# A change to a kernel

A Trainium2 kernel in raw Bass. Each change is traced through the code before it is run; then its result is given, and at the end why.

## The inputs

The reference program's inputs, by name, type and shape:

~~~text
x: float32 [1250, 512]
src: int32 [40000]
dst: int32 [40000]
edge_attr_20: float32 [40000, 20]
edge_attr_3: float32 [40000, 3]
edge_weight: float32 [40000]
L0_gnn_W1: float32 [512, 512]
L0_gnn_b1: float32 [512]
L0_gnn_W2: float32 [512, 512]
L0_gnn_b2: float32 [512]
L1_gnn_W_self1: float32 [512, 512]
L1_gnn_W_neigh1: float32 [512, 512]
L1_gnn_b1: float32 [512]
L1_gnn_W_self2: float32 [512, 512]
L1_gnn_W_neigh2: float32 [512, 512]
L1_gnn_b2: float32 [512]
L2_gnn_W: float32 [512, 512]
L2_gnn_bias: float32 [512]
L3_gnn_W_in2f_s: float32 [128, 128]
L3_gnn_W_in2f_v: float32 [128, 128]
L3_gnn_Wf1: float32 [20, 128]
L3_gnn_bf1: float32 [128]
L3_gnn_Wf2: float32 [128, 768]
L3_gnn_bf2: float32 [768]
L3_gnn_W1_s: float32 [256, 128]
L3_gnn_W1_v: float32 [256, 128]
L3_gnn_W2_s: float32 [128, 128]
L3_gnn_W2_v: float32 [128, 128]
~~~

## The kernel

This version passes the check below. Parts that the changes do not touch are left out, as marked.

~~~python
import math
from contextlib import ExitStack
import numpy as np
import concourse.bass as bass
from concourse import mybir
P = 128
N, D, E = 1250, 512, 40000
NT = (N + P - 1) // P
TAIL = N - (NT - 1) * P
KT = D // P
PIECES = [(0, 512), (512, 512), (1024, N - 1024)]
EP, EJ = 125, 320
PARTS = 2
PJ = EJ // PARTS
LJ = 32
SRC = PARTS
BUCKETS = [NT * NT] * PARTS + [NT]
COL0 = [h * PJ for h in range(PARTS)] + [0]
COLS = [PJ] * PARTS + [EJ]
QUANT_LOG2 = [7] * PARTS + [9]
LOTS_PER_BANK = [4] * PARTS + [16]
AB = 4
PART_CHUNKS = 2 * AB * math.ceil((E // PARTS + NT * NT * (P - 1)) // P / (2 * AB))
PAIR_CHUNKS = PARTS * PART_CHUNKS
GROUP = 4
GROUPS = (E + NT * (GROUP * P - 1)) // (GROUP * P)
GROUPS += GROUPS % 2
SRC_CHUNKS = GROUPS * GROUP
CHUNKS = [PART_CHUNKS] * PARTS + [SRC_CHUNKS]
SLOTS = [PART_CHUNKS] * PARTS + [GROUPS]
PAIR_COLS, SRC_COLS = 4, 32
STAGED = 4
BURST = 8
FILL = 44
assert SRC_CHUNKS % FILL == 0
C_ONE, C_Y, C_R, C_SRC, C_DST = 20, 21, 24, 25, 26
ATT = 21
SIDE = C_DST - ATT
PRODUCTS = 6
AW_COLS = (NT - 1) * N + NT * P
MSG = 8 * P
Y0 = float(1.0 / np.sqrt(4.0 * np.pi))
Y1_SCALE = float(np.sqrt(3.0 / (4.0 * np.pi)))
EPS = 1e-5
STAGES = [("l0_xT", NT), ("l0_up", NT), ("l0_agg", 12), ("l0_down", NT),
          ("l1_xT", NT), ("deg", 3), ("l1a_agg", 12), ("l1a_out", NT),
          ("l1b_xT", NT), ("l1b_agg", 12), ("l1b_out", NT),
          ("l2_xT", NT), ("l2_h", NT), ("l2_agg", NT), ("l3_xT", NT), ("l3_z", NT)]
NB = 8
def build(nc, x, src, dst, edge_attr_20, edge_attr_3, edge_weight,
          l0_w1, l0_b1, l0_w2, l0_b2, l1_ws1, l1_wn1, l1_b1, l1_ws2, l1_wn2, l1_b2,
          l2_w, l2_b, w_in_s, w_in_v, wf1, bf1, wf2, bf2, w1_s, w1_v, w2_s, w2_v, out):
    f32, bf16, i32, u32 = mybir.dt.float32, mybir.dt.bfloat16, mybir.dt.int32, mybir.dt.uint32
    ALU, ACT, AX = mybir.AluOpType, mybir.ActivationFunctionType, mybir.AxisListType
    ds = bass.ds
    pair_tables = [nc.dram_tensor(f"pair_table{h}", [P * PART_CHUNKS, PAIR_COLS], f32, kind="Internal").ap() for h in range(PARTS)]
    src_table = nc.dram_tensor("src_table", [P * SRC_CHUNKS, SRC_COLS], f32, kind="Internal").ap()
    records = nc.dram_tensor("records", [EP, EJ * SRC_COLS], f32, kind="Internal").ap()
    z_table = nc.dram_tensor("z_table", [N, D], f32, kind="Internal").ap()
    ctx = ExitStack()
    with ctx:
        def sb(name, shape, dt=f32):
            return ctx.enter_context(nc.sbuf_tensor(name, shape, dt))
        def sem(name):
            return ctx.enter_context(nc.semaphore(name))
        adj_t = sb("adj_t", [P, 2 * AW_COLS])
        adj = adj_t[:, :].rearrange("p (k n) -> p k n", k=2)
        dense = sb("dense", [P, NT * D + 2 * KT * N])
        xb = dense[:, 0:NT * D].rearrange("p (t n) -> p t n", t=NT)
        T1 = dense[:, NT * D:NT * D + KT * N].rearrange("p (k n) -> p k n", k=KT)
        T2 = dense[:, NT * D + KT * N:NT * D + 2 * KT * N].rearrange("p (k n) -> p k n", k=KT)
        xa_t = sb("xa", [P, NT * D])
        xa = xa_t[:, :].rearrange("p (t n) -> p t n", t=NT)
        wring = sb("wring", [P, 2, KT, D])
        shared = sb("shared", [P, N + D])
        PAIR_AT = 7168
        pair_sb = dense[:, PAIR_AT:PAIR_AT + PAIR_CHUNKS * PAIR_COLS].rearrange("p (h c) -> p h c", h=PARTS)
        rdeg = shared[:, 0:N]
        bias_sb = shared[:, N:N + D]
        iota = sb("iota", [P, P])
        ident = sb("ident", [P, P])
        onesb = sb("onesb", [P, P], bf16)
        trib = sb("trib", [P, P], bf16)
        tri2 = sb("tri2", [LJ, 2 * LJ], bf16)
        ident2 = sb("ident2", [2 * LJ, LJ], bf16)
        iotab = sb("iotab", [P, P], bf16)
        window = sb("window", [P, 2 * LJ], bf16)
        ones_f = sb("ones_f", [P, P])
        pcol = sb("pcol", [P, 1])
        ybuf = sb("ybuf", [P, D])
        pair_rows = dense[:, 14592:14592 + EJ].bitcast(i32)
        src_rows = sb("src_rows", [P, EJ], i32)[:, :]
        pair_offs = ybuf[0:1, 0:PAIR_CHUNKS].bitcast(i32)
        src_offs = sb("src_offs", [1, P], i32)[:, :]
        rows_i = [pair_rows[:, h * PJ:(h + 1) * PJ] for h in range(PARTS)] + [src_rows]
        offs = [pair_offs[:, h * PART_CHUNKS:(h + 1) * PART_CHUNKS] for h in range(PARTS)] + [src_offs]
        b1col = sb("b1col", [P, KT])
        lnt = sb("lnt", [P, 12])
        at = [0]
        def carve(parts, n, dt=f32):
            words = n if dt != bf16 else (n + 1) // 2
            v = adj_t[0:parts, at[0]:at[0] + words]
            at[0] += words
            return v if dt == f32 else v.bitcast(dt)
        ind = [carve(EP, COLS[k] * BUCKETS[k], bf16).rearrange("p (j b) -> p j b", b=BUCKETS[k]) for k in range(PARTS + 1)]
        src_i, dst_i, tmp_i, tmp2_i = [carve(EP, EJ, i32) for _ in range(4)]
        src_tile, dst_tile, tmp_f, weight_f = [carve(EP, EJ) for _ in range(4)]
        pair_key = carve(EP, EJ)
        keys = [pair_key[:, h * PJ:(h + 1) * PJ] for h in range(PARTS)] + [src_tile]
        pos_f = carve(EP, EJ)
        sq = ind[1][:, :, :].rearrange("p a b -> p (a b)")[:, 0:2 * 3 * EJ].bitcast(f32).rearrange("p (j i) -> p j i", i=3)
        xyz = carve(EP, 3 * EJ).rearrange("p (j i) -> p j i", i=3)
        prod_w = max(LOTS_PER_BANK[k] * BUCKETS[k] for k in range(PARTS + 1))
        prod = [dense[0:EP, 13952:13952 + prod_w], carve(EP, prod_w)]
        cnt_col = prod[1][0:LJ, 0:COLS[SRC] // LJ * NT]
        cnt_w = [COLS[k] // LJ * BUCKETS[k] for k in range(PARTS + 1)]
        zeros_w = carve(P, max(cnt_w), bf16)
        cnt_sb = [carve(LJ, w, bf16) for w in cnt_w]
        rest_i = carve(P, max(cnt_w), i32)
        base_i = carve(P, max(cnt_w), i32)
        base_parts = carve(P, max(cnt_w), bf16)
        nch_i, end_c, start_c, step_w, cmp_w, nch_f = [carve(P, BUCKETS[0], i32 if k == 0 else f32) for k in range(6)]
        offcol = carve(P, 4)
        chunk_no = carve(P, 4)
        fill = dense[:, 12928:12928 + PART_CHUNKS * PAIR_COLS]
        assert at[0] <= 2 * AW_COLS
        rec0 = dense[0:EP, 0:EJ * SRC_COLS].rearrange("p (j w) -> p j w", w=SRC_COLS)
        pair_rec = dense[0:EP, EJ * SRC_COLS:EJ * (SRC_COLS + PAIR_COLS)].rearrange("p (j w) -> p j w", w=PAIR_COLS)
        attr_half = wring[0:EP, :, :, :].rearrange("p a b c -> p (a b c)")[:, 0:EJ // 2 * 20].rearrange("p (j w) -> p j w", w=20)
        fill32 = dense[:, EJ * (SRC_COLS + PAIR_COLS):EJ * (SRC_COLS + PAIR_COLS) + FILL * SRC_COLS].rearrange("p (c w) -> p c w", w=SRC_COLS)
        st_idx = sb("st_idx", [P, 2, STAGED], i32)
        st_rec = sb("st_rec", [P, 2, 4 * SRC_COLS])
        sel_b = dense[:, 0:2 * AB * P].bitcast(bf16).rearrange("p (c k n) -> p c k n", k=2, n=P)
        sel_f = dense[:, 2 * AB * P:6 * AB * P].rearrange("p (c k n) -> p c k n", k=2, n=P)
        assert KT * N <= PJ * BUCKETS[0] // 2
        xT0 = adj_t[:, 0:KT * N].rearrange("p (k n) -> p k n", k=KT)
        at[0] = 0
        agg = carve(P, NT * MSG)
        zg = carve(P, 2 * GROUP * D).rearrange("p (s c n) -> p s c n", s=2, c=GROUP)
        recg = carve(P, 2 * GROUP * SRC_COLS).rearrange("p (s c w) -> p s c w", s=2, c=GROUP)
        side = carve(P, 2 * GROUP * SIDE).rearrange("p (s c w) -> p s c w", s=2, c=GROUP)
        dsti = carve(P, 2 * GROUP, i32).rearrange("p (s c) -> p s c", s=2)
        msg = carve(P, GROUP * (MSG + P)).rearrange("p (c n) -> p c n", c=GROUP)
        hT = carve(P, 2 * D).rearrange("p (s n) -> p s n", s=2)
        att = carve(P, 2 * GROUP * PRODUCTS * ATT, bf16).rearrange("p (s c k w) -> p s c k w", s=2, c=GROUP, k=PRODUCTS)
        att_rest = carve(P, GROUP * ATT).rearrange("p (c w) -> p c w", c=GROUP)
        fT = carve(PRODUCTS * ATT, 2 * D, bf16).rearrange("p (s n) -> p s n", s=2)
        identb = carve(P, P, bf16)
        sp = carve(P, D)
        vy = carve(P, GROUP * P).rearrange("p (c n) -> p c n", c=GROUP)
        oh = carve(P, GROUP * P).rearrange("p (c n) -> p c n", c=GROUP)
        aT = carve(P, 2 * MSG).rearrange("p (s m n) -> p s m n", s=2, m=8)
        svT = T1[:, 1, 0:2 * D].rearrange("p (s n) -> p s n", s=2)
        assert at[0] <= 2 * AW_COLS
        wl = wring[:, :, :, :].rearrange("p a b c -> p (a b c)")
        wl_at = [0]
        def wcarve(parts, n, dt=f32):
            words = n if dt != bf16 else n // 2
            v = wl[0:parts, wl_at[0]:wl_at[0] + words]
            wl_at[0] += words
            return v if dt == f32 else v.bitcast(dt)
        in_w = wcarve(P, 2 * P).rearrange("p (k n) -> p k n", k=2)
        w1s = wcarve(P, 2 * P).rearrange("p (k n) -> p k n", k=2)
# ... lines 164 to 177 left out
        ps = [ctx.enter_context(nc.psum_tensor(f"ps{i}", [P, 512], f32)) for i in range(6)]
        ps67 = ctx.enter_context(nc.psum_tensor("ps67", [P, 1024], f32))
        bank = [ps[i][:, :] for i in range(6)] + [ps67[:, 0:512], ps67[:, 512:1024]]
# ... lines 181 to 205 left out
        pair_in = [sem(f"pair_in{h}") for h in range(PARTS)]
# ... lines 207 to 213 left out
        sel_ready = sem("sel_ready")
        selw_ready = sem("selw_ready")
        blk_done, blk_added = sem("blk_done"), sem("blk_added")
# ... lines 217 to 237 left out
        def wait_alone(eng, s, value):
            eng.wait_ge(s, value).then_inc(tick, 1)
        class Chain:
            def __init__(self, eng, s):
                self.eng, self.s, self.n = eng, s, 0
            def __call__(self, ins):
                self.n += 1
                ins.then_inc(self.s, 1)
                self.eng.wait_ge(self.s, self.n)
# ... lines 247 to 252 left out
        def rows_of(t):
            return P if t < NT - 1 else TAIL
        PAIR_SCATTERED = 16 * PJ // 2
        SRC_SCATTERED = 16 * EJ // 2
        AB_IT = PAIR_CHUNKS // (2 * AB)
        PART_IT = AB_IT // PARTS
# ... lines 259 to 262 left out
        def _(sp_eng):
# ... lines 264 to 279 left out
            sp_eng.dma_start(xa[0:TAIL, NT - 1, :], x[(NT - 1) * P:N, :]).then_inc(x_in, 16)
            sp_eng.dma_start(b1col[:, :], l0_b1.rearrange("(m p) -> p m", p=P), allow_slow_non_contiguous=True).then_inc(b1_in, 16)
            ring = [(l0_w1, None), (l0_w2, None), (l1_ws1, "l0_agg"), (l1_wn1, "l0_down"),
                    (l1_ws2, "l1a_out"), (l1_wn2, "l1a_out"), (l2_w, "l1b_out")]
            sp_eng.wait_ge(attr_used, 2)
            biases = {1: (l0_b2, None), 3: (l1_b1, "l0_down"), 5: (l1_b2, "l1a_out"), 6: (l2_b, "l1b_out")}
            for q, (w, after) in enumerate(ring):
# ... lines 287 to 289 left out
                if q == 1:
# ... lines 291 to 293 left out
                    for h in range(PARTS):
                        for k in range(2):
                            sp_eng.wait_ge(pair_scat[h][k], PAIR_SCATTERED)
                        sp_eng.dma_start(pair_sb[:, h, :], pair_tables[h].rearrange("(p c) w -> p (c w)", p=P)).then_inc(pair_in[h], 16)
                    sp_eng.wait_ge(blk_added, PAIR_CHUNKS)
                    sp_eng.dma_start(xb[:, 0:NT - 1, :], x[0:(NT - 1) * P, :].rearrange("(t p) n -> p t n", p=P)).then_inc(x_again, 16)
                    sp_eng.dma_start(xb[0:TAIL, NT - 1, :], x[(NT - 1) * P:N, :]).then_inc(x_again, 16)
# ... lines 301 to 316 left out
            def load_group(i, s):
                g = 2 * i + s
                if not isinstance(i, int) or i > 0:
                    wait_alone(sp_eng, att_step, 4 * (g - 1))
                    wait_alone(sp_eng, side_ready, g - 1)
                    wait_alone(sp_eng, dsti_ready, g - 1)
                sp_eng.dma_start(recg[:, s, :, :].rearrange("p c w -> p (c w)"),
                                 tsrc[:, ds(g * (GROUP * SRC_COLS), GROUP * SRC_COLS)]).then_inc(rec_in[s], 16)
            for k in range(2):
                sp_eng.wait_ge(src_scat[k], SRC_SCATTERED)
# ... lines 327 to 333 left out
        def _(pool):
# ... lines 335 to 345 left out
            for h in range(2):
                link(g.tensor_scalar(tri2[:, h * LJ:(h + 1) * LJ], iota[0:LJ, 0:LJ], pcol[0:LJ, :], None, ALU.is_gt))
                link(g.tensor_copy(ident2[h * LJ:(h + 1) * LJ, :], ident[h * LJ:(h + 1) * LJ, h * LJ:(h + 1) * LJ]))
            g.tensor_copy(iotab[:, :], iota[:, :]).then_inc(consts, 1)
            link(g.memset(fill, 0.0))
            fv = fill.rearrange("p (c w) -> p c w", w=PAIR_COLS)
# ... lines 352 to 369 left out
            def stage(i, k):
                j = i * (2 * STAGED) + k * STAGED
                pool.dma_start(st_rec[0:EP, k, :], records[:, ds(j * SRC_COLS, STAGED * SRC_COLS)]).then_inc(st_load[k], 16)
                g.tensor_copy(st_idx[0:EP, k, :], rows_i[SRC][0:EP, ds(j, STAGED)]).then_inc(staged, 1)
            def scatter(i, k):
                wait_alone(pool, staged, 2 * i + k + 1)
                wait_alone(pool, st_load[k], 16 * (i + 1))
                for c in range(STAGED):
                    g.indirect_dma_start(out=src_table, out_offset=bass.IndirectOffsetOnAxis(ap=st_idx[0:EP, k, c:c + 1].bitcast(u32), axis=0),
                                         in_=st_rec[0:EP, k, c * SRC_COLS:(c + 1) * SRC_COLS], in_offset=None).then_inc(src_scat[k], 16)
            def turn(i):
                for k in range(2):
                    if not isinstance(i, int) or i > 0:
                        wait_alone(pool, src_scat[k], 16 * STAGED * i)
                    stage(i, k)
                    scatter(i, k)
# ... lines 386 to 390 left out
            def split(i, s):
                gi = 2 * i + s
                if not (isinstance(gi, int) and gi < 2):
                    wait_alone(pool, fT_done, gi - 1)
                x, parts = recg[:, s, :, 0:ATT], att[:, s, :, :, :]
                g.tensor_copy(parts[:, :, 0:3, :], x.unsqueeze(2).to_broadcast([P, GROUP, 3, ATT])).then_inc(att_step, 1)
                wait_alone(pool, att_step, 4 * gi + 1)
                g.tensor_tensor(att_rest, x, parts[:, :, 0, :], ALU.subtract).then_inc(att_step, 1)
                wait_alone(pool, att_step, 4 * gi + 2)
                g.tensor_copy(parts[:, :, 3:5, :], att_rest.unsqueeze(2).to_broadcast([P, GROUP, 2, ATT])).then_inc(att_step, 1)
                wait_alone(pool, att_step, 4 * gi + 3)
                g.tensor_tensor(parts[:, :, 5, :], att_rest, parts[:, :, 3, :], ALU.subtract).then_inc(att_step, 1)
            def gather(i, s, c):
                gi = 2 * i + s
# ... lines 405 to 418 left out
                g.indirect_dma_start(out=zg[:, s, c, :], out_offset=None, in_=z_table,
                                     in_offset=bass.IndirectOffsetOnAxis(ap=dsti[:, s, c:c + 1].bitcast(u32), axis=0)).then_inc(z_in[s][c], 16)
            def group(i, s, tail=False):
                nxt = (i, 1) if s == 0 else (i + 1, 0)
                for c in range(GROUP):
                    if c < 2:
                        gather(i, s, c + 2)
                    elif not tail:
                        gather(*nxt, c - 2)
# ... lines 428 to 439 left out
        def _(pe):
            mm = nc.tensor.matmul
            def bank_for(name, k):
                n = first[name] + k
                if n >= NB:
                    before, kb = place[n - NB]
                    pe.wait_ge(done[before], kb + 1)
                return bank[n % NB]
            def agg_T(name, feats, ready, k_of):
                for m in range(KT):
                    for q, (c0, w) in enumerate(PIECES):
# ... lines 451 to 456 left out
                        if name == "l0_agg":
                            tiles = [t for t in range(NT) if c0 <= t * P < c0 + w]
                            for t in tiles:
                                r = rows_of(t)
                                last = mm(b[:, t * P - c0:t * P - c0 + r], feats[:, t, m * P:(m + 1) * P], ident[:, 0:r],
                                          start=False, stop=t == tiles[-1])
                        last.then_inc(full, 1)
            def transposed(name, feats, ready):
                for t in range(NT):
                    b, r = bank_for(name, t), rows_of(t)
                    if ready is not None:
                        pe.wait_ge(ready, t + 1)
                    for m in range(KT):
                        last = nc.tensor.transpose(b[:, m * P:m * P + r], feats[0:r, t, m * P:(m + 1) * P], ident[0:r, 0:r])
                    last.then_inc(full, 1)
            def rows_product(name, parts):
                for t in range(NT):
                    b, r = bank_for(name, t), rows_of(t)
                    for a, (lhs, w) in enumerate(parts):
                        for k in range(KT):
                            last = mm(b[0:r, :], lhs[:, k, t * P:t * P + r], w[:, k, :], start=a == 0 and k == 0,
                                      stop=a == len(parts) - 1 and k == KT - 1)
                    last.then_inc(full, 1)
            def sort(s):
                B, L, LT = BUCKETS[s], LOTS_PER_BANK[s], COLS[s] // LJ
                W = LT * B
                if s != SRC:
                    if s:
                        pe.wait_ge(offs_out, s)
                    mm(bank[0][0:LJ, 0:W], zeros_w[0:EP, 0:LJ], zeros_w[0:EP, 0:W], start=True, stop=False)
                    for t in range(LT):
                        pe.wait_ge(ind_ready[s], t + 1)
                        for j in range(LJ):
                            mm(bank[0][0:LJ, t * B:(t + 1) * B], window[0:EP, LJ - 1 - j:2 * LJ - 1 - j],
                               ind[s][:, t * LJ + j, :], start=False, stop=False)
                    mm(bank[0][0:LJ, 0:W], zeros_w[0:EP, 0:LJ], zeros_w[0:EP, 0:W], start=False, stop=True).then_inc(cnt_done[s], 1)
                pe.wait_ge(cnt_sb_ready[s], 1)
                for t in range(LT):
                    for t2 in range(t + 1):
                        lhs = tri2[:, :] if t2 == t else onesb[0:LJ, 0:2 * LJ]
                        mm(bank[1][0:2 * LJ, t * B:(t + 1) * B], lhs, cnt_sb[s][:, t2 * B:(t2 + 1) * B],
                           start=t2 == 0, stop=t2 == t)
                for t in range(LT):
                    last = mm(bank[2][:, 0:B], onesb[0:LJ, :], cnt_sb[s][:, t * B:(t + 1) * B], start=t == 0, stop=t == LT - 1)
                last.then_inc(base_done[s], 1)
                pe.wait_ge(base_ready[s], 2)
                if s == SRC:
                    pe.wait_ge(ind_ready[s], 1)
                for n in range(COLS[s] // L):
                    b = 4 + n % 2
                    if n >= 2:
                        pe.wait_ge(pos_read[s], n - 1)
                    t, j = n * L // LJ, n * L % LJ
                    mm(bank[b][0:EP, 0:L * B], trib[0:EP, 0:EP],
                       ind[s][:, n * L:(n + 1) * L, :].rearrange("p a b -> p (a b)"), start=True, stop=False)
                    for c in range(L):
                        col = ident2[:, j + c:j + c + 1].to_broadcast([2 * LJ, EP])
                        last = mm(bank[b][0:EP, c * B:(c + 1) * B], col, base_parts[0:2 * LJ, t * B:(t + 1) * B], start=False, stop=c == L - 1)
                    last.then_inc(pos_done[s], 1)
                tiles = math.ceil(SLOTS[s] / P)
                pe.wait_ge(offs_ready[s], tiles)
                for t in range(tiles):
                    last = mm(bank[3][0:1, t * P:(t + 1) * P], offcol[:, t:t + 1], ident[:, :], start=True, stop=True)
                last.then_inc(off_done[s], 1)
            pe.wait_ge(consts, 1)
            for s in range(PARTS):
                sort(s)
            def blocks(i, h):
                for c in range(h * AB, (h + 1) * AB):
                    n = i * (2 * AB) + c
                    if c == h * AB and not (isinstance(i, int) and i == 0):
                        pe.wait_ge(blk_added, n - AB)
                    pe.wait_ge(selw_ready, n + 1)
                    mm(bank[c][:, 0:P], sel_b[:, c, 0, :], sel_b[:, c, 1, :], start=True, stop=True)
                    mm(bank[c][:, P:2 * P], sel_f[:, c, 0, :], sel_f[:, c, 1, :], start=True, stop=True).then_inc(blk_done, 1)
            def x_times_w1():
                pe.wait_ge(x_in, 33)
                transposed("l0_xT", xa, None)
                pe.wait_ge(w_in[0], 16)
                pe.wait_ge(done["l0_xT"], NT)
                rows_product("l0_up", [(xT0, wring[:, 0, :, :])])
            w0, w1 = wring[:, 0, :, :], wring[:, 1, :, :]
            pe.wait_ge(offs_out, PARTS)
            x_times_w1()
            pe.wait_ge(done["l0_up"], NT)
            sort(SRC)
            pe.wait_ge(offs_out, PARTS + 1)
            pe.wait_ge(adj_zero, 1)
            blocks(0, 0)
            blocks(0, 1)
            with pe.Fori(1, AB_IT) as i:
                blocks(i, 0)
                blocks(i, 1)
            pe.wait_ge(blk_added, PAIR_CHUNKS)
            agg_T("l0_agg", xa, None, 0)
            pe.wait_ge(w_in[1], 16)
            pe.wait_ge(done["l0_agg"], 12)
            rows_product("l0_down", [(T2, w1)])
            transposed("l1_xT", xa, done["l0_down"])
            for q, (c0, w) in enumerate(PIECES):
                b = bank_for("deg", q)
                pe.wait_ge(ones_ready, 1)
                for t in range(NT):
                    last = mm(b[:, 0:w], ones_f[:, :], adj[:, 0, t * N + c0:t * N + c0 + w], start=t == 0, stop=t == NT - 1)
                last.then_inc(full, 1)
            agg_T("l1a_agg", xa, None, 0)
# ... lines 563 to 579 left out
            for t in range(NT):
                b, r = bank_for("l2_agg", t), rows_of(t)
                for k in range(NT):
                    last = mm(b[0:r, :], adj[0:rows_of(k), 1, k * N + t * P:k * N + t * P + r], xb[0:rows_of(k), k, :],
                              start=k == 0, stop=k == NT - 1)
                last.then_inc(full, 1)
            for t in range(NT):
                b, r = bank_for("l3_xT", t), rows_of(t)
                pe.wait_ge(done["l2_agg"], t + 1)
                for m in range(KT):
                    part = xa[0:r, t, 0:P] if m == 0 else xa[0:r, t, P + m - 1:D:3]
                    last = nc.tensor.transpose(b[:, m * P:m * P + r], part, ident[0:r, 0:r])
                last.then_inc(full, 1)
            pe.wait_ge(in_w_ready, 1)
            for t in range(NT):
                b, r = bank_for("l3_z", t), rows_of(t)
                pe.wait_ge(done["l3_xT"], t + 1)
                for m in range(KT):
                    last = mm(b[0:r, m * P:(m + 1) * P], T2[:, m, t * P:t * P + r], in_w[:, 0 if m == 0 else 1, :], start=True, stop=True)
                last.then_inc(full, 1)
            bU, bW = bank[1], bank[2:2 + GROUP]
            def attrs_T(i, s):
                gi = 2 * i + s
                pe.wait_ge(att_step, 4 * gi + 4)
                if not (isinstance(i, int) and gi == 0):
                    pe.wait_ge(fT_ready, gi)
                for c in range(GROUP):
                    last = nc.tensor.transpose(fT_bank[:, c * P:(c + 1) * P], att[:, s, c, :, :].rearrange("p k w -> p (k w)"), identb)
                last.then_inc(fT_done, 1)
            def filter_in(i, s):
                gi = 2 * i + s
                pe.wait_ge(fT_ready, gi + 1)
                if not (isinstance(i, int) and gi == 0):
                    pe.wait_ge(h_ready, gi)
                mm(bU, wf1_sb, fT[:, s, :], start=True, stop=True).then_inc(u_done, 1)
            def filter_out(i, s, c):
                n = GROUP * (2 * i + s) + c
                if c == 0:
                    pe.wait_ge(h_ready, 2 * i + s + 1)
                if not (isinstance(n, int) and n < GROUP):
                    pe.wait_ge(msg_ready, n - GROUP + 1)
                mm(bW[c], hT[:, s, c * P:(c + 1) * P], wf2_sb, start=True, stop=False)
                mm(bW[c], onesb[0:3, :], bf2_b, start=False, stop=True).then_inc(filt_done, 1)
            def scatter(i, s, c):
                gi = 2 * i + s
                n = GROUP * gi + c
                pe.wait_ge(msg_ready, n + 1)
                pe.wait_ge(cmul_ready, n + 1)
                pe.wait_ge(oh_ready, n + 1)
                if c == 0 and not (isinstance(i, int) and gi == 0):
                    pe.wait_ge(agg_added, gi)
                for h in range(2):
                    last = mm(bank[6 + h], oh[:, c, :], msg[:, c, h * D:(h + 1) * D], start=c == 0, stop=c == GROUP - 1)
                last.then_inc(scat_chunk, 1)
            def group(i, s, tail=False):
                nxt = (i, 1) if s == 0 else (i + 1, 0)
                filter_out(i, s, 2)
# ... lines 637 to 660 left out
            group(L3_IT - 1, 0)
            group(L3_IT - 1, 1, tail=True)
            pe.wait_ge(agg_added, GROUPS)
            tbank = [(bank[0], bank[1]), (bank[4], bank[5])]
            svbank, obank = (bank[2], bank[6]), (bank[3], bank[7])
            def sums_T(t):
                s = t % 2
                if t >= 2:
                    pe.wait_ge(aT_ready, 2 * (t - 1))
                for m in range(8):
                    col = t * MSG + m * P
                    last = nc.tensor.transpose(tbank[s][m // 4][:, (m % 4) * P:(m % 4) * P + P], agg[:, col:col + P], ident[:, :])
                last.then_inc(t_done, 1)
            def mixed(t):
                s = t % 2
                pe.wait_ge(aT_ready, 2 * (t + 1))
                if t >= 2:
                    pe.wait_ge(svT_ready, t - 1)
                for k in range(2):
                    mm(svbank[s][:, 0:P], w1s[:, k, :], aT[:, s, k, :], start=k == 0, stop=k == 1)
                for k in range(2):
                    last = mm(svbank[s][:, P:D], w1v[:, k, :], aT[:, s, 2 + 3 * k:5 + 3 * k, :].rearrange("p m n -> p (m n)"),
                              start=k == 0, stop=k == 1)
                last.then_inc(sv_done, 1)
            def outputs(t):
                s = t % 2
                pe.wait_ge(svT_ready, t + 1)
                if t >= 2:
                    pe.wait_ge(o_read, t - 1)
                for m in range(KT):
                    last = mm(obank[s][:, m * P:(m + 1) * P], svT[:, s, m * P:(m + 1) * P], w2sv[:, 0 if m == 0 else 1, :], start=True, stop=True)
                last.then_inc(o_done, 1)
            sums_T(0)
# ... lines 694 to 701 left out
        def _(act):
            A = nc.scalar.activation
            link = Chain(act, achain)
            act.dma_start(weight_f, edge_weight.rearrange("(p j) -> p j", p=EP)).then_inc(weight_in, 16)
            for h in range(2):
                act.wait_ge(attr_in, 16 * (h + 1))
                A(rec0[:, h * (EJ // 2):(h + 1) * (EJ // 2), 0:20], attr_half, ACT.Copy).then_inc(attr_used, 1)
            act.wait_ge(attr_used, 2)
            act.wait_ge(weight_in, 16)
            A(rec0[:, :, C_R:C_R + 1], weight_f.unsqueeze(2), ACT.Copy).then_inc(recs_ready, 1)
            act.wait_ge(sq_ready, 1)
            A(tmp_f, tmp_f, ACT.Sqrt).then_inc(norm_ready, 1)
            def taken(name, k):
                act.wait_ge(full, first[name] + k + 1)
                return bank[(first[name] + k) % NB]
            def copies_T(name, to=T2):
                for t in range(NT):
                    r = rows_of(t)
                    A(to[:, :, t * P:t * P + r], taken(name, t).rearrange("p (k n) -> p k n", k=KT)[:, :, 0:r], ACT.Copy).then_inc(done[name], 1)
            act.wait_ge(offs_out, 1)
            copies_T("l0_xT", xT0)
            for t in range(NT):
                A(xa[0:rows_of(t), t, :], taken("l0_up", t)[0:rows_of(t), :], ACT.Copy).then_inc(done["l0_up"], 1)
            def sel_w(i, h):
                for c in range(h * AB, (h + 1) * AB):
                    n = i * (2 * AB) + c
                    act.wait_ge(sel_ready, n + 1)
                    A(sel_f[:, c, 0, :], sel_b[:, c, 0, :], ACT.Copy)
                    A(sel_f[:, c, 1, :], sel_b[:, c, 1, :], ACT.Copy, scale=dense[:, ds(n * PAIR_COLS + (PAIR_AT + 2), 1)]).then_inc(selw_ready, 1)
            for h in range(2):
                sel_w(0, h)
            with act.Fori(1, AB_IT) as i:
                for h in range(2):
                    sel_w(i, h)
            act.wait_ge(b1_in, 16)
            for m in range(KT):
                for q, (c0, w) in enumerate(PIECES):
                    A(T2[:, m, c0:c0 + w], taken("l0_agg", m * 3 + q)[:, 0:w], ACT.Relu, bias=b1col[:, m:m + 1]).then_inc(done["l0_agg"], 1)
            def roots(a):
                for t in range(NT):
                    r = rows_of(t)
                    act.wait_ge(var_ready, a * NT + t + 1)
                    A(lnt[0:r, 8:9], lnt[0:r, 8:9], ACT.Sqrt).then_inc(std_ready, 1)
            roots(0)
            copies_T("l1_xT")
            copies_T("l1b_xT")
            roots(1)
            copies_T("l2_xT")
            for t in range(NT):
                r = rows_of(t)
                A(xb[0:r, t, :], taken("l2_h", t)[0:r, :], ACT.Copy).then_inc(done["l2_h"], 1)
            roots(2)
            copies_T("l3_xT")
            for t in range(NT):
                r = rows_of(t)
                A(xb[0:r, t, :], taken("l3_z", t)[0:r, :], ACT.Copy).then_inc(done["l3_z"], 1)
                act.wait_ge(done["l3_z"], t + 1)
                act.dma_start(z_table[t * P:t * P + r, :], xb[0:r, t, :]).then_inc(z_out, 16)
            def attrs(i, s):
                gi = 2 * i + s
                act.wait_ge(fT_done, gi + 1)
                if not (isinstance(gi, int) and gi < 2):
                    act.wait_ge(u_done, gi - 1)
                A(fT[:, s, :], fT_bank, ACT.Copy).then_inc(fT_ready, 1)
            def softplus_exp(i, s):
                gi = 2 * i + s
                act.wait_ge(u_done, gi + 1)
                if not (isinstance(gi, int) and gi == 0):
                    act.wait_ge(h_ready, gi)
                A(sp, bank[1], ACT.Abs).then_inc(sp_chain, 1)
                act.wait_ge(sp_chain, 2 * gi + 1)
                A(sp, sp, ACT.Exp, scale=-1.0).then_inc(sp_chain, 1)
            def softplus_log(i, s):
                gi = 2 * i + s
                act.wait_ge(sp_chain, 2 * gi + 2)
                A(sp, sp, ACT.Ln, scale=0.5, bias=half_t).then_inc(sp_ready, 1)
            def c_part(i, s, c):
                n = GROUP * (2 * i + s) + c
                act.wait_ge(msg_a, n + 1)
                if not (isinstance(n, int) and n < GROUP):
                    act.wait_ge(scat_chunk, n - GROUP + 1)
                for k in range(3):
                    last = A(msg[:, c, (2 + k) * P:(3 + k) * P], msg[:, c, MSG:MSG + P], ACT.Copy,
                             scale=side[:, s, c, C_Y - ATT + k:C_Y - ATT + k + 1])
                last.then_inc(cmul_ready, 1)
            def group(i, s, tail=False):
                nxt = (i, 1) if s == 0 else (i + 1, 0)
                c_part(i, s, 0)
                if not tail:
                    attrs(*nxt)
                c_part(i, s, 1)
                if not tail:
                    softplus_exp(*nxt)
                c_part(i, s, 2)
                if not tail:
                    softplus_log(*nxt)
                c_part(i, s, 3)
# ... lines 799 to 810 left out
            def sums(t):
                s = t % 2
                act.wait_ge(t_done, t + 1)
                if t >= 2:
                    act.wait_ge(sv_done, t - 1)
                for h in range(2):
                    A(aT[:, s, 4 * h:4 * h + 4, :].rearrange("p m n -> p (m n)"), bank[4 * s + h], ACT.Copy).then_inc(aT_ready, 1)
            sums(0)
            for t in range(NT):
# ... lines 820 to 826 left out
                sv = bank[2 + 4 * s]
                A(svT[:, s, P:D], sv[:, P:D], ACT.Copy).then_inc(act_sv, 1)
                spt = sp[:, s * P:(s + 1) * P]
                link(A(spt, sv[:, 0:P], ACT.Abs))
                link(A(spt, spt, ACT.Exp, scale=-1.0))
                A(spt, spt, ACT.Ln, scale=0.5, bias=half_t).then_inc(act_sv, 1)
            act.wait_ge(var_ready, 3 * NT + 1)
            A(stat[:, 1, :], stat[:, 1, :], ACT.Sqrt).then_inc(std_ready, 1)
# ... lines 835 to 839 left out
        def _(dve):
# ... lines 841 to 856 left out
            def sort(s):
                B, L, q, LT = BUCKETS[s], LOTS_PER_BANK[s], QUANT_LOG2[s], COLS[s] // LJ
                W = LT * B
                for t in range(LT if s != SRC else 1):
                    j = slice(t * LJ, (t + 1) * LJ) if s != SRC else slice(0, EJ)
                    w = j.stop - j.start
                    v.tensor_tensor(ind[s][:, j, :], keys[s][:, j].unsqueeze(2).to_broadcast([EP, w, B]),
                                    iota[0:EP, 0:B].unsqueeze(1).to_broadcast([EP, w, B]), ALU.is_equal).then_inc(ind_ready[s], 1)
                if s == 0:
                    dve.wait_ge(weight_in, 16)
# ... lines 867 to 884 left out
                link(v.tensor_tensor_scan(end_c[:, 0:B], ones_f[:, 0:B], nch_f[:, 0:B], 0.0, ALU.mult, ALU.add))
                link(v.tensor_tensor(start_c[:, 0:B], end_c[:, 0:B], nch_f[:, 0:B], ALU.subtract))
                link(v.tensor_scalar(start_c[:, 0:B], start_c[:, 0:B], float(1 << q), None, ALU.mult))
                R = 2 * LJ
# ... lines 889 to 891 left out
                v.tensor_copy(base_parts[LJ:R, 0:W], rest_i[LJ:R, 0:W]).then_inc(base_ready[s], 1)
                v.tensor_tensor(base_parts[0:LJ, 0:W], base_i[0:LJ, 0:W], rest_i[0:LJ, 0:W], ALU.subtract).then_inc(base_ready[s], 1)
                def chunk_steps():
                    for t in range(math.ceil(SLOTS[s] / P)):
                        link(v.tensor_scalar(cmp_w[:, 0:B], end_c[:, 0:B], chunk_no[:, t:t + 1], None, ALU.is_le))
                        link(v.tensor_tensor(cmp_w[:, 0:B], cmp_w[:, 0:B], step_w[:, 0:B], ALU.mult))
                        v.tensor_reduce(offcol[:, t:t + 1], cmp_w[:, 0:B], AX.X, ALU.add).then_inc(offs_ready[s], 1)
                        dve.wait_ge(offs_ready[s], t + 1)
# ... lines 900 to 910 left out
                        dve.wait_ge(pos_step[s], n + 1)
                        o = slice((n + 1) * L - LJ, (n + 1) * L)
                        j = slice(c0 + o.start, c0 + o.stop)
                        link(v.tensor_copy(tmp_i[:, j], pos_f[:, j]))
                        link(v.tensor_scalar(tmp2_i[:, j], tmp_i[:, j], P - 1, None, ALU.bitwise_and))
                        link(v.tensor_scalar(tmp_i[:, j], tmp_i[:, j], 7, None, ALU.arith_shift_right))
                        v.scalar_tensor_tensor(rows_i[s][0:EP, o], tmp2_i[:, j], float(CHUNKS[s]), tmp_i[:, j], ALU.mult, ALU.add).then_inc(rows_ready[s], 1)
                        if o.start == 0:
                            chunk_steps()
                dve.wait_ge(off_done[s], 1)
                v.tensor_copy(offs[s], bank[3][0:1, 0:math.ceil(SLOTS[s] / P) * P]).then_inc(offs_out, 1)
                dve.wait_ge(offs_out, s + 1)
            v.memset(ones_f[:, :], 1.0).then_inc(ones_ready, 1)
            dve.wait_ge(ones_ready, 1)
            for s in range(PARTS):
                sort(s)
            dve.wait_ge(xyz_in, 16)
            link(v.tensor_tensor(sq, xyz, xyz, ALU.mult))
            v.tensor_reduce(tmp_f, sq, AX.X, ALU.add).then_inc(sq_ready, 1)
            dve.wait_ge(norm_ready, 1)
            link(v.reciprocal(tmp_f, tmp_f))
            link(v.tensor_scalar(tmp_f, tmp_f, Y1_SCALE, None, ALU.mult))
            v.tensor_tensor(rec0[:, :, C_Y:C_Y + 3], xyz, tmp_f.unsqueeze(2).to_broadcast([EP, EJ, 3]), ALU.mult).then_inc(recs_ready, 1)
            sort(SRC)
            dve.wait_ge(full, first["l0_up"] + NT)
            v.memset(adj_t[:, :], 0.0).then_inc(adj_zero, 1)
            dve.wait_ge(adj_zero, 1)
            dve.wait_ge(pair_in[0], 16)
            def select(i, c):
                n = i * (2 * AB) + c
                col = n * PAIR_COLS + PAIR_AT
                v.tensor_scalar(sel_b[:, c, 0, :], iotab[:, :], dense[:, ds(col, 1)], None, ALU.is_equal)
                v.tensor_scalar(sel_b[:, c, 1, :], iotab[:, :], dense[:, ds(col + 1, 1)], None, ALU.is_equal).then_inc(sel_ready, 1)
            def half(i, h, first=False, last=False):
                n = i * (2 * AB) + h * AB
                if not last:
                    if not first:
                        dve.wait_ge(blk_done, n - AB)
                    select(i, h * AB)
                if not first:
                    before = n - 2 * AB
                    _, places = nc.values_load_multi_w_load_instructions(
                        pair_offs[0:1, ds(before, AB)], engines=[mybir.EngineType.DVE], min_val=0, max_val=AW_COLS - P,
                        skip_runtime_bounds_check_because="a sum of some of the steps between blocks; all of them make the last block's place")
                for k in range(AB):
                    if not first:
                        if last and k == 0:
                            dve.wait_ge(blk_done, before + AB)
                        if not (isinstance(n, int) and before + k == 0):
                            dve.wait_ge(blk_added, before + k)
                        a = adj[:, :, ds(places[k], P)]
                        v.tensor_tensor(a, a, bank[h * AB + k][:, 0:2 * P].rearrange("p (k n) -> p k n", k=2), ALU.add).then_inc(blk_added, 1)
                    if not last and k < AB - 1:
                        select(i, h * AB + k + 1)
            for h in range(2):
                half(0, h, first=True)
            for h in range(2):
                half(1, h)
            for p in range(PARTS):
                if p:
                    dve.wait_ge(pair_in[p], 16)
                with dve.Fori(2 if p == 0 else p * PART_IT, (p + 1) * PART_IT) as i:
                    for h in range(2):
                        half(i, h)
            for h in range(2):
                half(AB_IT, h, last=True)
            def taken(name, k):
                dve.wait_ge(full, first[name] + k + 1)
                return bank[(first[name] + k) % NB]
            norms = [0]
            def normalise(y, o, r):
                norms[0] += 1
                link(v.bn_stats(lnt[0:r, 0:6], y))
                link(v.bn_aggr(lnt[0:r, 6:8], lnt[0:r, 0:6]))
                v.tensor_scalar(lnt[0:r, 8:9], lnt[0:r, 7:8], EPS, None, ALU.add).then_inc(var_ready, 1)
                dve.wait_ge(std_ready, norms[0])
                link(v.reciprocal(lnt[0:r, 8:9], lnt[0:r, 8:9]))
                return v.tensor_scalar(o, y, lnt[0:r, 6:7], lnt[0:r, 8:9], ALU.subtract, ALU.mult)
            def residual(name, loaded, relu, old=xa):
                dve.wait_ge(bias_in, loaded)
                for t in range(NT):
                    r = rows_of(t)
                    y = ybuf[0:r, :]
                    if t:
                        dve.wait_ge(done[name], t)
                    link(v.tensor_tensor(y, taken(name, t)[0:r, :], bias_sb[0:r, :], ALU.add))
                    if relu:
                        link(v.scalar_tensor_tensor(y, y, 0.0, old[0:r, t, :], ALU.max, ALU.add))
# ... lines 999 to 1001 left out
            def scaled_T(name):
                for m in range(KT):
                    for q, (c0, w) in enumerate(PIECES):
                        v.tensor_tensor(T1[:, m, c0:c0 + w], taken(name, m * 3 + q)[:, 0:w], rdeg[:, c0:c0 + w], ALU.mult).then_inc(done[name], 1)
            dve.wait_ge(x_again, 32)
            residual("l0_down", 16, relu=False, old=xb)
            for q, (c0, w) in enumerate(PIECES):
                link(v.tensor_scalar(rdeg[:, c0:c0 + w], taken("deg", q)[:, 0:w], 1.0, None, ALU.max))
# ... lines 1010 to 1019 left out
            scaled_T("l1b_agg")
            residual("l1b_out", 48, relu=True)
            residual("l2_agg", 64, relu=True)
            dve.wait_ge(full, first["l2_h"] + NT)
            v.memset(half_t, 0.5).then_inc(l3w_ready, 1)
# ... lines 1025 to 1032 left out
            def deinterleave(o, i):
                o = o.rearrange("p (k h f) -> p h f k", k=2, h=2)
                i = i.rearrange("p (h f k) -> p h f k", h=2, k=2)
                for h in range(2):
                    link(v.tensor_copy(o[:, h], i[:, h]))
# ... lines 1038 to 1057 left out
            def hidden(i, s):
                gi = 2 * i + s
                dve.wait_ge(sp_ready, gi + 1)
                if not (isinstance(gi, int) and gi < 2):
                    dve.wait_ge(filt_done, GROUP * (gi - 1))
                v.scalar_tensor_tensor(hT[:, s, :], bank[1], 0.0, sp, ALU.max, ALU.add).then_inc(h_ready, 1)
            def one_hot(i, s, c):
                n = GROUP * (2 * i + s) + c
                if c == 0:
                    dve.wait_ge(side_ready, 2 * i + s + 1)
                if not (isinstance(n, int) and n < GROUP):
                    dve.wait_ge(scat_chunk, n - GROUP + 1)
                v.tensor_scalar(oh[:, c, :], iota[:, :], side[:, s, c, C_SRC - ATT:C_SRC - ATT + 1], side[:, s, c, C_R - ATT:C_R - ATT + 1],
                                ALU.is_equal, ALU.mult).then_inc(oh_ready, 1)
            def messages(i, s, c, nxt=None):
                n = GROUP * (2 * i + s) + c
# ... lines 1074 to 1095 left out
            def add_sums(i, s):
                gi = 2 * i + s
                off = dve.value_load(src_offs[0:1, ds(gi, 1)], min_val=0, max_val=(NT - 1) * MSG)
                dve.wait_ge(scat_chunk, GROUP * (gi + 1))
                if isinstance(gi, int) and gi == 0:
                    dve.wait_ge(agg_zero, 1)
                else:
                    dve.wait_ge(agg_added, gi)
                a = agg[:, ds(off, MSG)]
                v.tensor_tensor(a, a, ps67[:, :], ALU.add).then_inc(agg_added, 1)
            def group(i, s, head=False, tail=False):
                one_hot(i, s, 0)
                messages(i, s, 0)
                if not head:
                    add_sums(i if s == 1 else i - 1, 1 - s)
                for c in range(1, GROUP):
                    one_hot(i, s, c)
                    messages(i, s, c, nxt=(i if s == 0 else i + 1, 1 - s) if c == GROUP - 1 and not tail else None)
# ... lines 1114 to 1122 left out
            def activated(t):
                s = t % 2
                dve.wait_ge(act_sv, 2 * t + 2)
                v.scalar_tensor_tensor(svT[:, s, 0:P], bank[2 + 4 * s][:, 0:P], 0.0, sp[:, s * P:(s + 1) * P], ALU.max, ALU.add).then_inc(svT_ready, 1)
            def finish(t):
                s, r = t % 2, rows_of(t)
                dve.wait_ge(o_done, t + 1)
                y, o = xa[0:r, t, :], bank[3 + 4 * s]
                link(v.tensor_tensor(y[:, 0:P], o[0:r, 0:P], y[:, 0:P], ALU.add))
                yv = y[:, P:D].rearrange("p (d i) -> p i d", i=3)
                v.tensor_tensor(yv, o[0:r, P:D].rearrange("p (i d) -> p i d", i=3), yv, ALU.add).then_inc(o_read, 1)
                dve.wait_ge(o_read, t + 1)
                link(v.bn_stats(lnt[0:r, 0:6], y))
                link(v.bn_aggr(stat[0:r, :, t], lnt[0:r, 0:6]))
# ... lines 1137 to 1144 left out
            for t in range(NT):
                y = xa[0:rows_of(t), t, :]
                r = rows_of(t)
                v.tensor_scalar(y, y, stat[0:r, 0, t:t + 1], stat[0:r, 1, t:t + 1], ALU.subtract, ALU.mult).then_inc(y_ready, 1)
def kernel(x, src, dst, edge_attr_20, edge_attr_3, edge_weight, L0_gnn_W1, L0_gnn_b1, L0_gnn_W2, L0_gnn_b2,
           L1_gnn_W_self1, L1_gnn_W_neigh1, L1_gnn_b1, L1_gnn_W_self2, L1_gnn_W_neigh2, L1_gnn_b2,
# ... lines 1151 to 1163 left out
    for name, a in given.items():
        a = np.ascontiguousarray(a)
        arrays["in_" + name] = a
        aps[name] = nc.dram_tensor("in_" + name, a.shape, mybir.dt.from_np(a.dtype), kind="ExternalInput").ap()
    aps["out"] = nc.dram_tensor("out_x", (N, D), mybir.dt.float32, kind="ExternalOutput").ap()
# ... lines 1169 to 1172 left out
~~~

## The check

Each version is built for the chip and then run in the instruction-level simulator with its race detector on. The run must end, and the outputs must be finite and agree with the reference within bounds. A version can fail by a data race, a semaphore race, a deadlock, NaN or inf, wrong values, a read of memory that it has not written, or a refusal by the build. The simulator fills memory that was never written with NaN and refuses most reads of bytes that still belong to an earlier tile. The race detector takes semaphore waits and drains, with what follows from them, as order. Queue order serves between TensorE's matmuls and transposes, except in the row-tile case below; on another engine it does not order a compute instruction's write after an earlier compute instruction's read, whatever the distance. It also counts as data races, when nothing orders them, two engines on one PSUM bank and 32-partition quadrant, reads included; two matmuls from different row tiles of one tiling mode into one bank and quadrant; and two Pool instructions in which different Q7 cores both read or both write the same 16 partitions, the cores being counted from each operand's start partition. A wait on an engine's compute instruction covers its earlier compute instructions. Most reads of SBUF or PSUM bytes last written under another tensor's name are refused, padding included.

## Change 1, to the kernel above

~~~diff
--- before.py
+++ after.py
@@ -50,7 +50,7 @@
 def build(nc, x, src, dst, edge_attr_20, edge_attr_3, edge_weight,
           l0_w1, l0_b1, l0_w2, l0_b2, l1_ws1, l1_wn1, l1_b1, l1_ws2, l1_wn2, l1_b2,
           l2_w, l2_b, w_in_s, w_in_v, wf1, bf1, wf2, bf2, w1_s, w1_v, w2_s, w2_v, out):
-    f32, bf16, i32, u32 = mybir.dt.float32, mybir.dt.bfloat16, mybir.dt.int32, mybir.dt.uint32
+    f32, f32r, bf16, i32, u32 = mybir.dt.float32, mybir.dt.float32r, mybir.dt.bfloat16, mybir.dt.int32, mybir.dt.uint32
     ALU, ACT, AX = mybir.AluOpType, mybir.ActivationFunctionType, mybir.AxisListType
     ds = bass.ds
     pair_tables = [nc.dram_tensor(f"pair_table{h}", [P * PART_CHUNKS, PAIR_COLS], f32, kind="Internal").ap() for h in range(PARTS)]
@@ -65,7 +65,9 @@
             return ctx.enter_context(nc.semaphore(name))
         adj_t = sb("adj_t", [P, 2 * AW_COLS])
         adj = adj_t[:, :].rearrange("p (k n) -> p k n", k=2)
-        dense = sb("dense", [P, NT * D + 2 * KT * N])
+        with nc.sbuf_tensor("dense", [P, NT * D + 2 * KT * N], f32) as dense:
+            pass
+        dense_r = sb("dense_r", [P, NT * D + 2 * KT * N], f32r)
         xb = dense[:, 0:NT * D].rearrange("p (t n) -> p t n", t=NT)
         T1 = dense[:, NT * D:NT * D + KT * N].rearrange("p (k n) -> p k n", k=KT)
         T2 = dense[:, NT * D + KT * N:NT * D + 2 * KT * N].rearrange("p (k n) -> p k n", k=KT)
@@ -130,8 +132,10 @@
         fill32 = dense[:, EJ * (SRC_COLS + PAIR_COLS):EJ * (SRC_COLS + PAIR_COLS) + FILL * SRC_COLS].rearrange("p (c w) -> p c w", w=SRC_COLS)
         st_idx = sb("st_idx", [P, 2, STAGED], i32)
         st_rec = sb("st_rec", [P, 2, 4 * SRC_COLS])
-        sel_b = dense[:, 0:2 * AB * P].bitcast(bf16).rearrange("p (c k n) -> p c k n", k=2, n=P)
-        sel_f = dense[:, 2 * AB * P:6 * AB * P].rearrange("p (c k n) -> p c k n", k=2, n=P)
+        sel = dense_r[:, 0:8 * AB * P].rearrange("p (c k n) -> p c k n", k=4, n=P)
+        HI_AT = PAIR_AT + PAIR_CHUNKS * PAIR_COLS
+        w_hi = dense_r[:, HI_AT:HI_AT + PAIR_CHUNKS].rearrange("p (h c) -> p h c", h=PARTS)
+        assert HI_AT + PAIR_CHUNKS <= 10 * 1024
         assert KT * N <= PJ * BUCKETS[0] // 2
         xT0 = adj_t[:, 0:KT * N].rearrange("p (k n) -> p k n", k=KT)
         at[0] = 0
@@ -527,8 +531,8 @@
                     if c == h * AB and not (isinstance(i, int) and i == 0):
                         pe.wait_ge(blk_added, n - AB)
                     pe.wait_ge(selw_ready, n + 1)
-                    mm(bank[c][:, 0:P], sel_b[:, c, 0, :], sel_b[:, c, 1, :], start=True, stop=True)
-                    mm(bank[c][:, P:2 * P], sel_f[:, c, 0, :], sel_f[:, c, 1, :], start=True, stop=True).then_inc(blk_done, 1)
+                    mm(bank[c][:, 0:2 * P], sel[:, c, 0, :], sel[:, c, 1:3, :].rearrange("p k n -> p (k n)"), start=True, stop=False)
+                    mm(bank[c][:, P:2 * P], sel[:, c, 0, :], sel[:, c, 3, :], start=False, stop=True).then_inc(blk_done, 1)
             def x_times_w1():
                 pe.wait_ge(x_in, 33)
                 transposed("l0_xT", xa, None)
@@ -726,8 +730,8 @@
                 for c in range(h * AB, (h + 1) * AB):
                     n = i * (2 * AB) + c
                     act.wait_ge(sel_ready, n + 1)
-                    A(sel_f[:, c, 0, :], sel_b[:, c, 0, :], ACT.Copy)
-                    A(sel_f[:, c, 1, :], sel_b[:, c, 1, :], ACT.Copy, scale=dense[:, ds(n * PAIR_COLS + (PAIR_AT + 2), 1)]).then_inc(selw_ready, 1)
+                    A(sel[:, c, 2, :], sel[:, c, 1, :], ACT.Copy, scale=dense[:, ds(n + HI_AT, 1)])
+                    A(sel[:, c, 3, :], sel[:, c, 1, :], ACT.Copy, scale=dense[:, ds(n * PAIR_COLS + (PAIR_AT + 3), 1)]).then_inc(selw_ready, 1)
             for h in range(2):
                 sel_w(0, h)
             with act.Fori(1, AB_IT) as i:
@@ -935,12 +939,17 @@
             dve.wait_ge(full, first["l0_up"] + NT)
             v.memset(adj_t[:, :], 0.0).then_inc(adj_zero, 1)
             dve.wait_ge(adj_zero, 1)
-            dve.wait_ge(pair_in[0], 16)
+            def split_weights(h):
+                dve.wait_ge(pair_in[h], 16)
+                rec = pair_sb[:, h, :].rearrange("p (c w) -> p c w", w=PAIR_COLS)
+                link(v.tensor_copy(w_hi[:, h, :], rec[:, :, 2]))
+                link(v.tensor_tensor(rec[:, :, 3], rec[:, :, 2], w_hi[:, h, :], ALU.subtract))
+            split_weights(0)
             def select(i, c):
                 n = i * (2 * AB) + c
                 col = n * PAIR_COLS + PAIR_AT
-                v.tensor_scalar(sel_b[:, c, 0, :], iotab[:, :], dense[:, ds(col, 1)], None, ALU.is_equal)
-                v.tensor_scalar(sel_b[:, c, 1, :], iotab[:, :], dense[:, ds(col + 1, 1)], None, ALU.is_equal).then_inc(sel_ready, 1)
+                v.tensor_scalar(sel[:, c, 0, :], iotab[:, :], dense[:, ds(col, 1)], None, ALU.is_equal)
+                v.tensor_scalar(sel[:, c, 1, :], iotab[:, :], dense[:, ds(col + 1, 1)], None, ALU.is_equal).then_inc(sel_ready, 1)
             def half(i, h, first=False, last=False):
                 n = i * (2 * AB) + h * AB
                 if not last:
@@ -968,7 +977,7 @@
                 half(1, h)
             for p in range(PARTS):
                 if p:
-                    dve.wait_ge(pair_in[p], 16)
+                    split_weights(p)
                 with dve.Fori(2 if p == 0 else p * PART_IT, (p + 1) * PART_IT) as i:
                     for h in range(2):
                         half(i, h)
~~~

### Trace

1. The diff, hunk by hunk.
 - Dtypes: adds the name `f32r`.
 - Allocation: `dense` is opened and closed at once in a `with`; `dense_r` of the same shape, dtype f32r, is allocated next.
 - Views: `sel_b` and `sel_f` go. `sel` covers `dense_r` words 0 to 4095 as 8 chunks × 4 planes × 128. `w_hi` is a `dense_r` view at `HI_AT`.
 - PE `blocks`: one 256-column matmul and one accumulating 128-column matmul into `bank[c]`.
 - ACT `sel_w`: planes 2 and 3 are plane 1 scaled by `dense[:, n + HI_AT]` and by pair record column 3.
 - DVE: `split_weights(h)` replaces the bare `pair_in` waits; `select` writes planes 0 and 1 of `sel`.

2. Numbers. `PART_CHUNKS`: (20000 + 100·127)//128 = 255, rounded up to a multiple of 8 gives 256. `PAIR_CHUNKS` = 512, `AB_IT` = 64, `PART_IT` = 32. `pair_sb` is words 7168 to 9215; `HI_AT` = 9216; `w_hi` is 9216 to 9727, within the assert's 10240. `dense` has 5120 + 10000 = 15120 words. `sel` ends at 4096, below 7168, so the new views do not overlap each other.

3. Do `dense` and `dense_r` share bytes? The first is released before the second is requested, with equal size and nothing between, so the freed space is there to be taken. Space also speaks for it: `adj_t` is 25060 words = 100240 B, `dense` 60480 B, `xa` 20480 B, `wring` 16384 B, `shared` 7048 B, together 204632 B. A second 60480 B would not fit in the roughly 208 KiB that the Trainium skill's SBUF page calls usable. The code's intent is thus two names for one range, which makes the writer's name matter for most reads.

4. PSUM. The first matmul has `start=True` over columns 0 to 255 of `bank[c]`: 256 fp32, 1 KiB, one bank. The second adds onto columns 128 to 255 with `start=False`. By the Trainium skill's PSUM page, the first clears the bank's bits and sets those of its columns, so the second accumulates. Does any other group open in that bank meanwhile? `blocks` takes banks 0 to 7, one chunk each, and the pair is issued back to back. The result is plane 0 times plane 1 in the first half, and plane 0 times (hi + lo) in the second, the layout that the DVE add reads.

5. Reuse of `sel`. For n = 0 to 7 the slots are fresh. In `half(1, 0)`, n = 8, DVE first does `dve.wait_ge(blk_done, n - AB)`, that is 4, so the matmuls of chunks 0 to 3 have finished reading before plane 0 of slot 0 is rewritten. ACT's overwrites of planes 2 and 3 follow `act.wait_ge(sel_ready, n + 1)`, which comes after that DVE wait. At i = 63, h = 1, n = 508 the wait is 504, covering the old slots 4 to 7. `blk_done` increments once per chunk on the second matmul, and PE matmuls complete in order. The two ACT instructions increment once, on the second, which covers the earlier one. No race opens here.

6. `split_weights` order. `link` waits after each instruction, so the subtract reads a finished `w_hi`, and column 3 is complete before any `select` of that half. Half 1 is split before `i = 32`; could ACT reach chunk 256 sooner? It waits for `sel_ready` 257, and the part 0 loop selects only through chunk 255. Closed by that count. Whether `records` has been stored before words 9216 to 9727 are overwritten rests on lines 291 to 293, left out; `pair_sb` overlays the same `rec0`, and `split_weights` waits for its DMA.

7. Operands. `tensor_scalar` takes bf16 `iotab` and an fp32 column of `dense`, and writes f32r. The matmul operands are both f32r, written by DVE or ACT under f32r. Nothing printed forbids this, though the Trainium skill does not say what the builder asks of f32r producers.

8. Names now, for each read.
 - `select` reads `dense[:, col]` and `col + 1`, columns 0 and 1 of `pair_sb`: last written by the DMA `sp_eng.dma_start(pair_sb[:, h, :], ...)`, under `dense`.
 - `link(v.tensor_copy(w_hi[:, h, :], rec[:, :, 2]))` reads `dense`, written by that DMA; it writes words 9216 onward under `dense_r`.
 - The subtract reads `rec` under `dense` and `w_hi` under `dense_r`, both matching, and writes column 3 under `dense`.
 - PE and ACT reads of `sel` are under `dense_r`, as are their writers.
 - The second ACT scale, `dense[:, ds(n * PAIR_COLS + (PAIR_AT + 3), 1)]`, reads column 3 under `dense`: matches.
 - The first ACT scale is `dense[:, ds(n + HI_AT, 1)]`. For n = 0 that is word 9216 under the name `dense`.

9. Who last wrote word 9216 under the name `dense`? Earlier `rec0` owned it, but `split_weights(0)` has since written words 9216 to 9471 through `w_hi`, a view of `dense_r`. ACT reaches the read only after `sel_ready` 1, which DVE raises after `split_weights(0)`. So on every schedule the last writer is `dense_r` and the reader names `dense`. The check refuses most reads of bytes last written under another tensor's name. No printed line rewrites word 9216 under `dense` in between, and the same holds for all 512 chunks.

10. Later readers. `xb` is reloaded by the `x_again` DMAs under `dense`, which covers words 0 to 4095 on all partitions; the unwritten tail rows lie in words 4608 to 5119, outside `sel`. `T1` words over `w_hi` are rewritten by `scaled_T` on all its pieces. These give no second fault on the printed lines.

11. Weighing. Ordering, PSUM accumulation and numeric splitting hold. The one fault found is the first `scale` read in `sel_w(0, 0)`, certain on any order, at chunk 0. The remaining doubt is whether the builder objects earlier to an f32r operand, which no printed line shows. The forecast is a refused read of another tensor's bytes.

Verdict before the run: it reads memory that it has not written, or goes out of bounds (chance of passing: 9 in 100).

### Result

The version read memory that it had not written, or went out of bounds.

~~~text
RuntimeError: Attempt to read data for sbuf tensor dense (id: 7) accessed memory that's potentially conflicting with
  - dense_r (line 63, 
~~~

## Trying a fix

Step 9 found it: the reader under `dense` (id 7) is the first `scale` in `sel_w`, at word `HI_AT` = 9216, whose owner is `dense_r`. Line 63, where the message is cut, is the `nc.sbuf_tensor` call inside `sb`, which allocated `dense_r`.

~~~diff
--- before.py
+++ after.py
@@ -731,5 +731,5 @@
                     n = i * (2 * AB) + c
                     act.wait_ge(sel_ready, n + 1)
-                    A(sel[:, c, 2, :], sel[:, c, 1, :], ACT.Copy, scale=dense[:, ds(n + HI_AT, 1)])
+                    A(sel[:, c, 2, :], sel[:, c, 1, :], ACT.Copy, scale=dense_r[:, HI_AT:HI_AT + PAIR_CHUNKS].bitcast(f32)[:, ds(n, 1)])
                     A(sel[:, c, 3, :], sel[:, c, 1, :], ACT.Copy, scale=dense[:, ds(n * PAIR_COLS + (PAIR_AT + 3), 1)]).then_inc(selw_ready, 1)
             for h in range(2):
~~~

The scale now reads the same word through `dense_r`, which `w_hi` wrote, so owner and reader agree for all 512 chunks. `bitcast(f32)` keeps the operand an fp32 scalar, and slicing with `ds` after a bitcast is already done on `pair_offs`. No count or space changes. The remaining risks are a read under the wrong name in a left-out line, and values if f32r rounding costs more than hi plus lo recovers. A pass is likely. Chance of passing: 85 in 100.

The patched version passed the check.

The pass confirms that the refused read was the first `scale` in `sel_w`, and that f32r splitting stays within the bounds; the patched version was not run on a chip. The patch only quiets the check: address, bits, order and both matmuls are unchanged, and no overlap or part of the change is given up.

## Why change 1 failed

The deciding rule comes from the check: most reads of bytes last written under another tensor's name are refused, whatever their order. Before the change the scale was column 2 of the pair record, which the `pair_in` DMA writes under `dense`, so writer and reader had one name. On a chip, by the code, `link` and `sel_ready` place the write before the read, so it would fetch the intended high parts. That is not run.

The trace in hindsight. Steps 8 and 9 decide the case and hold. Step 8's name-by-name table isolates the faulty scale from the column 3 scale, which the repair leaves untouched. The recounts hold: 256 chunks per part, 15120 words, 204632 bytes, and a `blk_done` wait of 4 at n = 8 and 504 at n = 508. The failing run settles step 3's inference that the two names share space, and the pass settles step 7's doubt about f32r operands in the build. Step 6 leaned on left-out lines for the store of `records`, and step 10 could see `scaled_T` called in print only for `l1b_agg`; the pass showed no fault at either place.

To carry over. When a change lays a second tensor name over the same SBUF bytes, list for every read, scale operands included, the name under which those bytes were last written. For most reads, correct ordering does not satisfy this check if the names differ.
